# A change to a kernel

A Trainium2 kernel in Tile. Each change is traced through the code before it is run; then its result is given, and at the end why.

## The inputs

From the reference program:

~~~python
kernel_name = 'mk_macaron_d1_jaxref_r4_edfe48'
_drawn_inputs = setup_inputs
def setup_inputs(seed: int=0):
    np.random.seed(seed)
    _w = jnp.asarray
    def _L0_attn_setup():
        import jax, jax.numpy as jnp
        import numpy as np
        B, T, D = (2, 512, 256)
        H = 16
        HD = D // H
        WINDOW = 128
        N_GLOBAL = 1
        SCALE = 1.0 / np.sqrt(HD)
        def _attend_mask(T):
            idx = jnp.arange(T)
            dist = jnp.abs(idx[:, None] - idx[None, :])
            attend = dist <= WINDOW
            glb = idx < N_GLOBAL
            attend = attend | glb[:, None] | glb[None, :]
            return attend
        key = jax.random.key(seed)
        ks = jax.random.split(key, 5)
        scale_w = 1.0 / np.sqrt(D)
        return {'x': jax.random.normal(ks[0], (B, T, D), dtype=jnp.float32), 'Wq': jax.random.normal(ks[1], (D, D), dtype=jnp.float32) * scale_w, 'Wk': jax.random.normal(ks[2], (D, D), dtype=jnp.float32) * scale_w, 'Wv': jax.random.normal(ks[3], (D, D), dtype=jnp.float32) * scale_w, 'Wo': jax.random.normal(ks[4], (D, D), dtype=jnp.float32) * scale_w}
    _L0_attn_in = _L0_attn_setup()
    def _L0_ffn_setup():
        import jax, jax.numpy as jnp
        import numpy as np
        CAPACITY_FACTOR = 1.25
        key = jax.random.key(seed)
        ks = jax.random.split(key, 6)
        B, S, H, E = (4, 1024, 256, 8)
        scale = 1.0 / np.sqrt(H)
        return {'tokens': jax.random.normal(ks[0], (B, S, H), dtype=jnp.float32), 'gate_w': jax.random.normal(ks[1], (E, H), dtype=jnp.float32) * scale, 'w1': jax.random.normal(ks[2], (E, H, H), dtype=jnp.float32) * scale, 'b1': jax.random.normal(ks[3], (E, H), dtype=jnp.float32) * 0.01, 'w2': jax.random.normal(ks[4], (E, H, H), dtype=jnp.float32) * scale, 'b2': jax.random.normal(ks[5], (E, H), dtype=jnp.float32) * 0.01}
    _L0_ffn_in = _L0_ffn_setup()
    _d = {'L0_attn_x': _L0_attn_in['x'], 'L0_attn_Wq': _L0_attn_in['Wq'], 'L0_attn_Wk': _L0_attn_in['Wk'], 'L0_attn_Wv': _L0_attn_in['Wv'], 'L0_attn_Wo': _L0_attn_in['Wo'], 'L0_ffn_gate_w': _L0_ffn_in['gate_w'], 'L0_ffn_w1': _L0_ffn_in['w1'], 'L0_ffn_b1': _L0_ffn_in['b1'], 'L0_ffn_w2': _L0_ffn_in['w2'], 'L0_ffn_b2': _L0_ffn_in['b2']}
    _x0 = _d['L0_attn_x']
    _d['L0_attn_x'] = jax.random.normal(jax.random.fold_in(jax.random.key(seed), 1), (4, 2048, 256), dtype=_x0.dtype)
    del _x0
    return _d
def setup_inputs(seed=0):
    import zlib
    import numpy as np
    out = dict(_drawn_inputs(seed))
    spreads = {}
    factors = {}
    for name, (base, spread) in spreads.items():
        noise = np.random.default_rng([zlib.crc32(name.encode()), seed]).standard_normal(out[name].shape)
        drawn = base * np.exp(spread * noise) if base else spread * noise
        out[name] = jnp.asarray(drawn.astype(out[name].dtype))
    for name, factor in factors.items():
        out[name] = (out[name] * factor).astype(out[name].dtype)
    return out
~~~

## The kernel

This version passes the check below. Parts that the changes do not touch are left out, as marked.

~~~python
from contextlib import ExitStack
import numpy as np
import concourse.bass as bass
import concourse.tile as tile
from concourse import mybir
from concourse.bass import ds
from concourse._compat import with_exitstack
F32 = mybir.dt.float32
F32R = mybir.dt.float32r
I32 = mybir.dt.int32
AF = mybir.ActivationFunctionType
ALU = mybir.AluOpType
AX = mybir.AxisListType
ET = mybir.EngineType
PSUM = bass.MemoryType.PSUM
P = 128
D = 256
H = 16
HD = 16
E = 8
WIN = 128
EPS = 1e-5
SCALE = 0.25
NEG = -1.0e30
ALL = (ET.PE, ET.DVE, ET.Activation, ET.Pool, ET.SP)
C_ID = 0
# ... lines 27 to 32 left out
def constants():
# ... lines 34 to 37 left out
    for h in range(2):
        for j in range(H):
            c[:, C_BD + h * H + j] = (j == 8 * h + p // HD)
    c[:, C_REV:C_REV + E] = E - np.arange(E)
    c[:, C_HM:C_HM + H] = (p[:, None] % H == np.arange(H)[None])
# ... lines 43 to 48 left out
def macaron(ctx: ExitStack, tc: tile.TileContext, x, wq, wk, wqT, wkT, wvT, woT,
            gT, w1T, b1, w2T, b2, cst, out):
    nc = tc.nc
    N = x.shape[0]
    T = 2048
    B = N // T
    NT = N // P
    NCH = N // 512
    CAP = int(1.25 * N / E)
    qD = tc.dram_tile([B * 2 * D, T], F32, name="qD")
    kD = tc.dram_tile([B * 2 * D, T], F32, name="kD")
    qp = tc.dram_tile([B * D, T], F32, name="qp")
# ... lines 61 to 67 stand in the diff
    cs = keep.tile([P, C_N], F32, name="cs")
    nc.sync.dma_start(cs, cst)
    ident = cs[:, C_ID:C_ID + P]
    ones = cs[:, C_ONE:C_ONE + P]
    bdm = cs[:, C_BD:C_BD + 32].rearrange("p (h j) -> p h j", h=2)
# ... lines 73 to 84 stand in the diff
        nc.vector.tensor_tensor(out=l_, in0=src, in1=h_, op=ALU.subtract)
    def kview(w):
        return w.rearrange("(k p) n -> p k n", p=P)
    def layernorm(pool, xt, nt, parts=P, tag=""):
        st = pool.tile([parts, nt, 6], F32, name="st" + tag)
        mv = pool.tile([parts, nt, 2], F32, name="mv" + tag)
        for t in range(nt):
            nc.vector.bn_stats(out=st[:, t, :], in_=xt[:, t, :])
        for t in range(nt):
            nc.vector.bn_aggr(out=mv[:, t, :], in_=st[:, t, :])
        ve = pool.tile([parts, nt], F32, name="ve" + tag)
        r = pool.tile([parts, nt], F32, name="r" + tag)
        tm = pool.tile([parts, nt], F32, name="tm" + tag)
        nc.vector.tensor_scalar(out=ve, in0=mv[:, :, 1], scalar1=EPS, scalar2=None, op0=ALU.add)
        nc.scalar.activation(tm, ve, AF.Ln)
        nc.scalar.activation(r, tm, AF.Exp, scale=-0.5)
        nc.vector.tensor_tensor(out=tm, in0=r, in1=r, op=ALU.mult)
# ... lines 102 to 108 stand in the diff
        return xh
    def mm3(out_, lh, ll, rh, rl, start, stop):
        nc.tensor.matmul(out_, lh, rh, start=start, stop=False)
        nc.tensor.matmul(out_, lh, rl, start=False, stop=False)
        nc.tensor.matmul(out_, ll, rh, start=False, stop=stop)
    class Proj:
        def __init__(self, stack, redo):
            self.redo = redo
            sfx = "r" if redo else ""
            self.w = w = stack.enter_context(tc.tile_pool(name="pw" + sfx, bufs=1))
            self.s = stack.enter_context(tc.tile_pool(name="ps" + sfx, bufs=2))
            self.pp = stack.enter_context(tc.tile_pool(name="pp" + sfx, bufs=1, space=PSUM))
            self.pv = stack.enter_context(tc.tile_pool(name="pv" + sfx, bufs=2, space=PSUM))
            self.pq = stack.enter_context(tc.tile_pool(name="pq" + sfx, bufs=3 if redo else 4, space=PSUM))
            nb = 1 if redo else B
# ... lines 124 to 127 left out
            self.wf = wf = w.tile([P, 2, 776], F32, name="wf")
            wn = w.tile([P, 2, 512], F32, name="wn")
            x0 = w.tile([B, 1, D], F32, name="x0")
            src = x1 if redo else x
            nc.sync.dma_start(x0[:, 0, :], src.rearrange("(b t) d -> b t d", b=B)[:, 0, :])
# ... lines 133 to 142 left out
            pt = self.pq.tile([P, 512], F32, name="qk")
# ... lines 144 to 147 left out
            pr = self.pq.tile([P, 512], F32, name="qk")
# ... lines 149 to 159 left out
            ah = w.tile([P, B, 2, 32], F32R, name="ah")
            al = w.tile([P, B, 2, 32], F32R, name="al")
# ... lines 162 to 175 left out
            else:
                for b in range(B):
                    nc.sync.dma_start(aD[b * P:(b + 1) * P, 0:64], f32(ah[:, b]).rearrange("p k n -> p (k n)"))
                    nc.sync.dma_start(aD[b * P:(b + 1) * P, 64:128], f32(al[:, b]).rearrange("p k n -> p (k n)"))
# ... lines 180 to 183 left out
        def chunk(self, b, cc):
            redo = self.redo
            s = self.s
            tok = ds(b * T + cc * 512, 512)
            crow = ds(b * (4 * P) + cc * P, P)
            cols = ds(cc * 512, 512)
            vb = 0 if redo else b
            xt = s.tile([P, 4, D], F32, name="xt")
            src = x1 if redo else x
            nc.sync.dma_start(xt, src[tok, :].rearrange("(t p) d -> p t d", p=P))
            if not redo:
                nc.gpsimd.dma_start(x1[tok, :].rearrange("(t p) d -> p t d", p=P), xt)
            xh = layernorm(s, xt, 4)
            px = self.pp.tile([P, 2, 512], F32, name="px")
            for t in range(4):
                for k in range(2):
                    nc.tensor.transpose(px[:, k, t * P:(t + 1) * P], xh[:, t, k * P:(k + 1) * P], ident)
            xT_h = s.tile([P, 2, 512], F32R, name="xT_h")
            xT_l = s.tile([P, 2, 512], F32R, name="xT_l")
# ... lines 203 to 211 stand in the diff
                    tk = slice(t * P, (t + 1) * P)
# ... lines 213 to 219 stand in the diff
            for m in range(4):
                pq = self.pq.tile([P, 512], F32, name="qk")
                for k in range(2):
                    mk = slice(m * P, (m + 1) * P)
                    mm3(pq, self.qk_h[:, k, mk], self.qk_l[:, k, mk], xT_h[:, k, :], xT_l[:, k, :],
                        k == 0, k == 1)
                th = s.tile([P, 512], F32R, name="th", bufs=3)
                tl = s.tile([P, 512], F32R, name="tl", bufs=3)
                split(th, tl, pq)
                dst = (qD if m < 2 else kD).rearrange("(b h l d) t -> b l h d t", h=H, l=2, d=HD)
                hs = slice(8 * (m % 2), 8 * (m % 2) + 8)
                for l, tt in enumerate((th, tl)):
                    nc.sync.dma_start(dst[ds(b, 1), l, hs, :, cols], f32(tt))
                if m < 2:
                    tp = s.tile([P, 16, 32], F32, name="tp")
                    nc.gpsimd.tensor_copy(tp, f32(th).rearrange("p (g i) -> p i g", i=16))
                    nc.sync.dma_start(qp[ds(b * D + m * P, P), cols], tp.rearrange("p i g -> p (i g)"))
    def route(pool, psum, lg, name):
        bc = lambda a: a.unsqueeze(2).to_broadcast([P, NT, E])
        bce = lambda a: a.unsqueeze(1).to_broadcast([P, NT, E])
        red = pool.tile([P, NT], F32, name="red")
        pr = pool.tile([P, NT, E], F32, name="pr")
        wt = pool.tile([P, NT, E], F32, name="wt")
        t0 = pool.tile([P, NT, E], F32, name="t0")
        o1 = pool.tile([P, NT, E], F32, name="o1")
        TT = nc.vector.tensor_tensor
        TR = nc.vector.tensor_reduce
        TR(out=red, in_=lg, op=ALU.max, axis=AX.X)
        TT(out=pr, in0=lg, in1=bc(red), op=ALU.subtract)
        nc.scalar.activation(pr, pr, AF.Exp)
        TR(out=red, in_=pr, op=ALU.add, axis=AX.X)
        nc.vector.reciprocal(red, red)
        TT(out=pr, in0=pr, in1=bc(red), op=ALU.mult)
        for k in range(2):
            src = pr if k == 0 else wt
            TR(out=red, in_=src, op=ALU.max, axis=AX.X)
            TT(out=t0, in0=src, in1=bc(red), op=ALU.is_ge)
            TT(out=t0, in0=t0, in1=bce(rev), op=ALU.mult)
            TR(out=red, in_=t0, op=ALU.max, axis=AX.X)
            TT(out=t0 if k else o1, in0=t0, in1=bc(red), op=ALU.is_equal)
            if k == 0:
                nc.vector.scalar_tensor_tensor(out=wt, in0=o1, scalar=-4.0, in1=pr, op0=ALU.mult, op1=ALU.add)
        TT(out=o1, in0=o1, in1=t0, op=ALU.add)
        TT(out=wt, in0=pr, in1=o1, op=ALU.mult)
        cnt = pool.tile([P, E], F32, name="cnt")
        TR(out=cnt, in_=o1.rearrange("p t e -> p e t"), op=ALU.add, axis=AX.X)
        pc = psum.tile([P, E], F32, name="pc")
        nc.tensor.matmul(pc, ones, cnt, start=True, stop=True)
        kp = pool.tile([P, E], F32, name="kp")
        nc.vector.tensor_scalar(out=kp, in0=pc, scalar1=float(CAP), scalar2=None, op0=ALU.is_le)
        fl = pool.tile([1, 1], I32, name="fl")
        TR(out=fl, in_=kp[0:1, :], op=ALU.max, axis=AX.X)
        v = nc.values_load(fl[0:1, 0:1], engines=ALL, min_val=0, max_val=1,
                           skip_runtime_bounds_check_because="a comparison's result, 0 or 1")
        return v, wt, kp
    def ffn(wt, kp, src, dst):
        with ExitStack() as st:
            w = st.enter_context(tc.tile_pool(name="fw", bufs=1))
            s = st.enter_context(tc.tile_pool(name="fs", bufs=1))
            ps = st.enter_context(tc.tile_pool(name="fp", bufs=2, space=PSUM))
# ... lines 280 to 292 left out
            with tc.For_i(0, NT, 1) as i:
# ... lines 294 to 297 left out
                xh = layernorm(s, acc, 1, tag="f")
                px = ps.tile([P, 2, P], F32, name="fx")
                for k in range(2):
                    nc.tensor.transpose(px[:, k, :], xh[:, 0, k * P:(k + 1) * P], ident)
                xT = s.tile([P, 2, P], F32, name="fxT")
                nc.vector.tensor_copy(xT, px)
                for e in range(E):
# ... lines 305 to 310 left out
                                             start=(k == 0), stop=(k == 1))
                        nc.scalar.activation(z[:, f, :], ph[:, f, :], AF.Identity, bias=b1s[:, e, f:f + 1])
                    nc.scalar.activation(ez, z, AF.Exp, scale=-1.0)
                    nc.vector.tensor_scalar(out=ez, in0=ez, scalar1=1.0, scalar2=None, op0=ALU.add)
                    nc.vector.reciprocal(ez, ez)
                    nc.vector.tensor_tensor(out=z, in0=z, in1=ez, op=ALU.mult)
                    py = ps.tile([P, D], F32, name="fy")
                    for k in range(2):
                        nc.tensor.matmul(py, z[:, k, :], w2s[:, e, k, :], start=(k == 0), stop=False)
                    nc.tensor.matmul(py, ones[0:1, :], b2s[:, e, :], start=False, stop=True)
# ... lines 321 to 326 stand in the diff
            pj.chunk(c // 4, c % 4)
# ... lines 328 to 338 stand in the diff
                pj = Proj(st2, True)
                with tc.For_i(0, B, 1) as ib:
                    pj.batch(ib)
                    with tc.For_i(0, 4, 1) as ic:
# ... lines 343 to 369 stand in the diff
        mx_tiles = {}
        ef = {}
        def load_khm(hh, qc):
            b, hf = divmod(hh, 2)
            lo, hi = max(0, 512 * qc - P), min(T, 512 * qc + 640)
            t_ = b2_.tile([P, 768], F32R, name="khm")
            src = kD.rearrange("(b h l d) t -> b l h d t", h=H, l=2, d=HD)[b, 0, 8 * hf:8 * hf + 8, :, lo:hi]
            nc.sync.dma_start(f32(t_[:, lo - (512 * qc - P):hi - (512 * qc - P)]), src)
            kh_tiles[hh, qc] = t_
        def load_bd(hh, sc):
            b, hf = divmod(hh, 2)
            t_ = bd_t[sc % 3]
            src = qp[b * D + hf * P:b * D + (hf + 1) * P, :].rearrange("r (c i g) -> r c i g", c=4, g=32)
            g0 = 16 * (sc % 2)
            for j in range(8):
                r = slice(j * HD, (j + 1) * HD)
                nc.sync.dma_start(f32(t_[r, r, :]), src[r, sc // 2, :, g0:g0 + 16])
        def max_group(hh, g):
            if g == 0:
                load_khm(hh, 0)
                load_bd(hh, 0)
                load_bd(hh, 1)
            if g % 16 == 0 and g // 16 + 2 < 8:
                load_bd(hh, g // 16 + 2)
            if g % 32 == 8 and g < 96:
# ... lines 395 to 440 stand in the diff
            vb = b2_.tile([P, D], F32, name="v0b")
            nc.gpsimd.dma_start(vb, vD[b * 4 * P:b * 4 * P + 1, 0:D].to_broadcast([P, D]))
            v0[b] = vb
            TR = nc.vector.tensor_reduce
            TT = nc.vector.tensor_tensor
            m1 = b2_.tile([P, H], F32, name="m1")
            TR(out=m1, in_=sq[:, b].rearrange("p t h -> p h t"), op=ALU.max, axis=AX.X)
            px = p_x.tile([P, 512], F32, name="px")
            nc.tensor.transpose(px[0:H, 0:P], m1, ident)
            m2 = b2_.tile([H, 1], F32, name="m2")
            TR(out=m2, in_=px[0:H, 0:P], op=ALU.max, axis=AX.X)
            dg = b2_.tile([H, H], F32, name="dg")
            nc.vector.tensor_scalar(out=dg, in0=ident[0:H, 0:H], scalar1=m2, scalar2=None, op0=ALU.mult)
            px = p_x.tile([P, 512], F32, name="px")
            nc.tensor.matmul(px[:, 0:H], ones[0:H, :], dg, start=True, stop=True)
            p0 = b2_.tile([P, 16, H], F32, name="p0", bufs=1)
            TT(out=p0, in0=sq[:, b], in1=px[:, 0:H].unsqueeze(1).to_broadcast([P, 16, H]), op=ALU.subtract)
            nc.scalar.activation(p0, p0, AF.Exp, scale=SCALE)
            TR(out=m1, in_=p0.rearrange("p t h -> p h t"), op=ALU.add, axis=AX.X)
            px = p_x.tile([P, 512], F32, name="px")
# ... lines 461 to 483 stand in the diff
            b, u = divmod(U, 4)
            kt = kp_t[sq_]
            cols = slice(1024 * sq_, 1024 * sq_ + 1024)
            for pr in range(2):
                for s in range(2):
                    r = (b * H + 4 * u + 2 * pr + s) * 32
                    q = 64 * s
                    nc.sync.dma_start(f32(kt[q:q + 32, pr, :]), kD[r:r + 32, cols])
                    nc.sync.dma_start(f32(kt[q + 32:q + 48, pr, :]), kD[r:r + 16, cols])
# ... lines 493 to 499 stand in the diff
                    q = 64 * s
                    nc.sync.dma_start(f32(qt[q:q + 16, pr, :]), qD[r:r + 16, :])
                    nc.sync.dma_start(f32(qt[q + 16:q + 48, pr, :]), qD[r:r + 32, :])
            units[U] = qt
        def load_v(b, c):
            nc.gpsimd.dma_start(vt_t[c][:, :, 0:HD, :].rearrange("p t d h -> p t (d h)"),
                                vD[(4 * b + c) * P:(4 * b + c + 1) * P, :].rearrange("p (t n) -> p t n", t=4))
        def load_m(U):
            b, u = divmod(U, 4)
            qt = f32(units[U])
            for pr in range(2):
                r = b * H + 4 * u + 2 * pr
                nc.sync.dma_start(bass.AP(qt.tensor, qt.offset + 48 * 2 * T + pr * T, [[64 * 2 * T, 2], [1, T]]),
                                  mD[r:r + 2, :])
        pt_tiles = {}
        pv_tiles = {}
        aq = {}
        def scores(U, kb, heads):
            kt = kp_of[U, kb // 8]
            qt = units[U]
            k0 = P * (kb % 8)
            q0 = max(0, P * (kb - 1))
            q1 = min(T, P * (kb + 2))
# ... lines 523 to 536 stand in the diff
            if kb > 0:
                nc.gpsimd.affine_select(out=pt[:, :, 0:P], in_=pt[:, :, 0:P], pattern=[[0, 4], [1, P]],
                                        compare_op=ALU.is_ge, fill=0.0, base=0, channel_multiplier=-1)
            if kb < 15:
                nc.gpsimd.affine_select(out=pt[:, :, 2 * P:3 * P], in_=pt[:, :, 2 * P:3 * P],
                                        pattern=[[0, 4], [-1, P]],
                                        compare_op=ALU.is_ge, fill=0.0, base=0, channel_multiplier=1)
        def values(U, kb):
            pt = pt_tiles.pop(kb)
            vt = vt_t[kb // 4]
            u = U % 4
            q0 = max(0, P * (kb - 1))
            q1 = min(T, P * (kb + 2))
            while q0 < q1:
                qb = q0 // 512
                e = min(q1, 512 * (qb + 1))
                first = kb == max(0, 4 * qb - 1)
                last = kb == min(15, 4 * qb + 4)
                if first:
                    pvt = p_v.tile([P, 512], F32, name="pv")
                    pv_tiles[qb] = pvt
                pv = pv_tiles[qb]
                c0 = q0 - P * (kb - 1)
                for h in range(4):
                    nc.tensor.matmul(pv[32 * h:32 * h + 32, q0 - 512 * qb:e - 512 * qb],
                                     vt[:, kb % 4, :, 4 * u + h], pt[:, h, c0:c0 + e - q0],
                                     start=first, stop=last, skip_group_check=True,
                                     tile_position=(0, 32 * h))
                if last:
                    norm(U, qb)
                q0 = e
# ... lines 568 to 574 stand in the diff
                aq[b, qb] = at
            at = aq[b, qb]
            def body():
                px = p_x.tile([P, 512], F32, name="px")
                for t in range(4):
                    nc.tensor.transpose(px[:, t * P:(t + 1) * P], ps_[:, t * P:(t + 1) * P], ident)
                pxv = px.rearrange("p (t h e) -> p t h e", t=4, h=4)
                e_ = ef[b, qb]
                sl = slice(4 * u, 4 * u + 4)
                TT = nc.vector.tensor_tensor
                lt = b2_.tile([P, 4, 4], F32, name="lt")
                TT(out=lt, in0=pxv[:, :, :, 16], in1=e_[:, :, 0, sl], op=ALU.mult)
                TT(out=lt, in0=lt, in1=e_[:, :, 1, sl], op=ALU.add)
                nc.vector.reciprocal(lt, lt)
                TT(out=e_[:, :, :, sl], in0=e_[:, :, :, sl], in1=lt.unsqueeze(2).to_broadcast([P, 4, 2, 4]),
                   op=ALU.mult)
                bc = lambda a: a.unsqueeze(3).to_broadcast([P, 4, 4, HD])
                TT(out=at[:, :, sl, :], in0=pxv[:, :, :, 0:HD], in1=bc(e_[:, :, 0, sl]), op=ALU.mult)
                tmp = b2_.tile([P, 4, 4, HD], F32, name="tmp")
                vb = v0[b].rearrange("p (e h) -> p h e", e=HD)[:, sl, :]
                nc.gpsimd.tensor_tensor(out=tmp, in0=vb.unsqueeze(1).to_broadcast([P, 4, 4, HD]),
                                        in1=bc(e_[:, :, 1, sl]), op=ALU.mult)
# ... lines 597 to 604 stand in the diff
            def s1():
                at = aq[b, qb].rearrange("p t h e -> p t (h e)")
                if qb == 0 and tp == 0:
                    nc.vector.tensor_copy(aq[b, qb][0:1, 0], o0[b].rearrange("p (e h) -> p h e", e=HD))
                px = p_x.tile([P, 512], F32, name="px")
                pxv = px.rearrange("p (t k n) -> p t k n", t=2, k=2)
                for t in range(2):
                    for k in range(2):
                        nc.tensor.transpose(pxv[:, t, k, :], at[:, 2 * tp + t, k * P:(k + 1) * P], ident)
                ah = b2_.tile([P, 2, 2, P], F32R, name="ah")
                al = b2_.tile([P, 2, 2, P], F32R, name="al")
                split(ah, al, pxv)
                xr = b2_.tile([P, 2, D], F32, name="xr", bufs=1)
                nc.sync.dma_start(xr, x1[tok:tok + 256, :].rearrange("(t p) d -> p t d", p=P))
                stt.update(ah=ah, al=al, xr=xr)
            def s2():
                px = p_x.tile([P, 512], F32, name="px")
                for t in range(2):
# ... lines 623 to 629 stand in the diff
            def s3():
                px = p_x.tile([P, 512], F32, name="px")
                pxv = px.rearrange("p (t k n) -> p t k n", t=2, k=2)
                for t in range(2):
                    for k in range(2):
# ... lines 635 to 651 stand in the diff
        load_q(0)
        for g in range(NG):
            max_group(0, g)
# ... lines 655 to 682 stand in the diff
                    load_q(U + 1)
                    load_k(U + 1, 0)
                if kb == 15 and U + 1 < NU:
                    load_m(U + 1)
# ... lines 687 to 699 stand in the diff
        v, wt, kp = route(rp, rps, LG2, "2")
        with tc.If(v > 0):
            ffn(wt, kp, out, out)
_INS = ['x', 'wq', 'wk', 'wqT', 'wkT', 'wvT', 'woT', 'gT', 'w1T', 'b1', 'w2T', 'b2', 'cst']
def layouts(i):
    a = {k: np.asarray(v) for k, v in i.items()}
    x = a['L0_attn_x']
    d = {
        'x': x.reshape(-1, x.shape[-1]),
        'wq': a['L0_attn_Wq'], 'wk': a['L0_attn_Wk'],
        'wqT': a['L0_attn_Wq'].T, 'wkT': a['L0_attn_Wk'].T,
        'wvT': a['L0_attn_Wv'].T, 'woT': a['L0_attn_Wo'].T,
        'gT': a['L0_ffn_gate_w'].T,
        'w1T': a['L0_ffn_w1'].transpose(0, 2, 1),
        'w2T': a['L0_ffn_w2'].transpose(0, 2, 1),
        'b1': a['L0_ffn_b1'].reshape(E, 2, P).transpose(2, 0, 1),
# ... lines 716 to 719 left out
def kernel(**inputs):
# ... lines 721 to 726 left out
    for name in _INS:
        a = arrays_in[name]
        arrays[f"in_{name}_dram"] = a
        args.append(nc.dram_tensor(f"in_{name}_dram", a.shape, mybir.dt.from_np(a.dtype), kind="ExternalInput").ap())
    args.append(nc.dram_tensor("out_0_dram", (shape[0] * shape[1], shape[2]), F32, kind="ExternalOutput").ap())
# ... lines 732 to 735 left out
~~~

## The check

Each version is built for the chip and then run in the instruction-level simulator with its race detector on. The run must end, and the outputs must be finite and agree with the reference within bounds. A version can fail by a data race, a semaphore race, a deadlock, NaN or inf, wrong values, a read of memory that it has not written, or a refusal by the build. The simulator fills memory that was never written with NaN and refuses most reads of bytes that still belong to an earlier tile. Tile gives a tile its slot at its first write; tiles of one tag take their slots in the order in which the code first writes them, while other ready work may be reordered; a deadlock over slots is found when the kernel is built.

## Change 1, to the kernel above

~~~diff
--- before.py
+++ after.py
@@ -61,7 +61,7 @@
     vD = tc.dram_tile([NCH * P, 4 * D], F32, name="vD")
     x1 = tc.dram_tile([N, D], F32, name="x1")
     mD = tc.dram_tile([B * H, T], F32, name="mD")
-    gD = tc.dram_tile([NCH * P, 160], F32, name="gD")
+    gD = tc.dram_tile([NCH * P, 128], F32, name="gD")
     aD = tc.dram_tile([B * P, 128], F32, name="aD")
     wD = tc.dram_tile([NT * P, E], F32, name="wD")
     keep = ctx.enter_context(tc.tile_pool(name="keep", bufs=1))
@@ -73,12 +73,12 @@
     rev = cs[:, C_REV:C_REV + E]
     band = cs[:, C_BAND:C_BAND + 272]
     hm = cs[:, C_HM:C_HM + H]
-    gsm = keep.tile([P, NT, 40], F32, name="gsm")
+    gsm = keep.tile([P, NT, 32], F32, name="gsm")
     LG2 = keep.tile([P, NT, E], F32, name="LG2")
     wo_h = keep.tile([P, 2, D], F32R, name="wo_h")
     wo_l = keep.tile([P, 2, D], F32R, name="wo_l")
-    gw_h = keep.tile([P, 2, E], F32R, name="gw_h")
-    gw_l = keep.tile([P, 2, E], F32R, name="gw_l")
+    gw2 = keep.tile([P, 2, 2 * E], F32R, name="gw2")
+    gwz = keep.tile([P, 2, 2 * E], F32R, name="gwz")
     f32 = lambda a: a.bitcast(F32)
     def split(h_, l_, src):
         nc.scalar.copy(h_, src)
@@ -102,7 +102,7 @@
         nc.vector.tensor_tensor(out=tm, in0=tm, in1=ve, op=ALU.mult)
         nc.vector.tensor_scalar(out=tm, in0=tm, scalar1=-0.5, scalar2=1.5, op0=ALU.mult, op1=ALU.add)
         nc.vector.tensor_tensor(out=r, in0=r, in1=tm, op=ALU.mult)
-        xh = pool.tile([parts, nt, D], F32, name="xh" + tag)
+        xh = pool.tile([parts, nt, D], F32, name="xh" + tag, bufs=1 if tag else None)
         for t in range(nt):
             nc.vector.tensor_scalar(out=xh[:, t, :], in0=xt[:, t, :], scalar1=mv[:, t, 0:1],
                                     scalar2=r[:, t:t + 1], op0=ALU.subtract, op1=ALU.mult)
@@ -203,9 +203,10 @@
             split(xT_h, xT_l, px)
             vst = s.tile([P, 4, HD, H], F32, name="vst")
             if redo:
-                gs = s.tile([P, 4, 40], F32, name="gs")
+                gs = s.tile([P, 4, 32], F32, name="gs")
             else:
                 gs = gsm[:, 4 * (4 * b + cc):4 * (4 * b + cc) + 4, :]
+                lg = lg1[:, 4 * (4 * b + cc):4 * (4 * b + cc) + 4, :]
             for t in range(4):
                 pv = self.pv.tile([P, 512], F32, name="pv")
                 for k in range(2):
@@ -213,7 +214,11 @@
                     mm3(pv[:, 0:296], xT_h[:, k, tk], xT_l[:, k, tk], self.vm_h[:, vb, k, :],
                         self.vm_l[:, vb, k, :], k == 0, k == 1)
                 nc.scalar.copy(vst[:, t].rearrange("p d h -> p h d"), pv[:, 0:256].rearrange("p (h d) -> p h d", d=HD))
-                nc.vector.tensor_copy(gs[:, t, :], pv[:, 256:296])
+                if redo:
+                    nc.vector.tensor_copy(gs[:, t, :], pv[:, 264:296])
+                else:
+                    nc.vector.tensor_copy(lg[:, t, :], pv[:, 256:264])
+                    nc.vector.tensor_copy(gs[:, t, :], pv[:, 264:296])
             nc.sync.dma_start(vD[crow, :], vst.rearrange("p t d h -> p (t d h)"))
             if redo:
                 nc.sync.dma_start(gD[crow, :], gs.rearrange("p t n -> p (t n)"))
@@ -321,6 +326,10 @@
                     nc.vector.scalar_tensor_tensor(out=acc[:, 0, :], in0=py, scalar=wti[:, e:e + 1],
                                                    in1=acc[:, 0, :], op0=ALU.mult, op1=ALU.add)
                 nc.sync.dma_start(dst[ds(i * P, P), :], acc[:, 0, :])
+    TABLES = "natural_log_exp_and_others"
+    nc.scalar.preload_act_table_set(TABLES)
+    lgp = ExitStack()
+    lg1 = lgp.enter_context(tc.tile_pool(name="lgp", bufs=1)).tile([P, NT, E], F32, name="lg1")
     with ExitStack() as st:
         pj = Proj(st, False)
         for c in range(NCH):
@@ -328,11 +337,13 @@
         wof = pj.w.tile([P, 2, D], F32, name="wof")
         nc.sync.dma_start(wof, kview(woT))
         split(wo_h, wo_l, wof)
-        split(gw_h, gw_l, pj.wf[:, :, 768:776])
+        nc.vector.memset(f32(gwz), 0.0)
+        split(gw2[:, :, 0:E], gw2[:, :, E:2 * E], pj.wf[:, :, 768:776])
+        nc.scalar.copy(gwz[:, :, 0:E], pj.wf[:, :, 768:776])
     with ExitStack() as st:
         rp = st.enter_context(tc.tile_pool(name="rp", bufs=1))
         rps = st.enter_context(tc.tile_pool(name="rps", bufs=1, space=PSUM))
-        v, wt, kp = route(rp, rps, gsm[:, :, 0:E], "1")
+        v, wt, kp = route(rp, rps, lg1, "1")
         with tc.If(v > 0):
             ffn(wt, kp, x1, x1)
             with ExitStack() as st2:
@@ -343,27 +354,31 @@
                         pj.chunk(ib, ic)
             nc.sync.dma_start(gsm.rearrange("p (c t) n -> p c (t n)", t=4),
                               gD.rearrange("(c p) n -> p c n", p=P))
+    lgp.close()
+    nc.scalar.preload_act_table_set(TABLES)
     with ExitStack() as st:
         bp = st.enter_context(tc.tile_pool(name="bp", bufs=1))
         b2_ = st.enter_context(tc.tile_pool(name="b2_", bufs=2))
         b3_ = st.enter_context(tc.tile_pool(name="b3_", bufs=3))
         p_s = st.enter_context(tc.tile_pool(name="p_s", bufs=3, space=PSUM))
         p_v = st.enter_context(tc.tile_pool(name="p_v", bufs=2, space=PSUM))
-        p_m = st.enter_context(tc.tile_pool(name="p_m", bufs=2, space=PSUM))
-        p_x = st.enter_context(tc.tile_pool(name="p_x", bufs=1, space=PSUM))
+        p_x = st.enter_context(tc.tile_pool(name="p_x", bufs=3, space=PSUM))
         NH = 2 * B
         NG = T // 16
         kp_t = [bp.tile([P, 2, 1024], F32R, name=f"kp{i}") for i in range(2)]
+        qt_t = [bp.tile([P, 2, T], F32R, name=f"qt{i}") for i in range(2)]
         bd_t = [bp.tile([P, P, 16], F32R, name=f"bd{i}") for i in range(3)]
         vt_t = [bp.tile([P, 4, 32, H], F32, name=f"vt{i}") for i in range(4)]
         for t_ in kp_t:
             nc.vector.memset(f32(t_), 1.0)
+        for t_ in qt_t:
+            nc.vector.memset(f32(t_), 0.0)
         for t_ in bd_t:
             nc.gpsimd.memset(f32(t_), 0.0)
         for t_ in vt_t:
             nc.vector.memset(t_[:, :, HD:2 * HD, :], 1.0)
-        s0 = gsm[:, :, 24:40].rearrange("p (b t) h -> p b t h", b=B)
-        sq = gsm[:, :, 8:24].rearrange("p (b t) h -> p b t h", b=B)
+        s0 = gsm[:, :, 16:32].rearrange("p (b t) h -> p b t h", b=B)
+        sq = gsm[:, :, 0:16].rearrange("p (b t) h -> p b t h", b=B)
         nc.vector.memset(s0[:, :, 0, :], NEG)
         nc.vector.memset(s0[0:1, :, 1, :], NEG)
         kh_tiles = {}
@@ -395,46 +410,72 @@
                 load_khm(hh, g // 32 + 1)
             if g % 32 == 0:
                 mxt = b2_.tile([P, 32], F32, name="mx")
-                mx_tiles[hh] = mxt
+                mx_tiles[hh, g // 32] = mxt
             lo = max(0, 16 * g - WIN)
             hi = min(T, 16 * g + 16 + WIN)
             off = lo - (16 * g - WIN)
             n = hi - lo
             k0 = lo - (512 * (g // 32) - P)
-            pm = p_m.tile([P, 512], F32, name="pm")
+            pm = p_x.tile([P, 512], F32, name="px")
             nc.tensor.matmul(pm[:, 0:n], bd_t[g // 16 % 3][:, :, g % 16], kh_tiles[hh, g // 32][:, k0:k0 + n],
                              start=True, stop=True)
             jk = b2_.tile([P, 272], F32, name="jk")
             nc.vector.tensor_tensor_reduce(out=jk[:, 0:n], in0=pm[:, 0:n], in1=band[:, off:off + n], scale=1.0,
                                            scalar=NEG, op0=ALU.add, op1=ALU.max,
-                                           accum_out=mx_tiles[hh][:, g % 32:g % 32 + 1])
+                                           accum_out=mx_tiles[hh, g // 32][:, g % 32:g % 32 + 1])
             if g % 32 == 31:
-                max_finish(hh, g // 32)
+                qc = g // 32
+                def fin1():
+                    max_finish2(hh, qc, max_finish(hh, qc))
+                if hh == 0:
+                    fin1()
+                else:
+                    add_chain([fin1])
         def max_finish(hh, qc):
             b, hf = divmod(hh, 2)
             px = p_x.tile([P, 512], F32, name="px")
-            nc.tensor.transpose(px[0:32, 0:P], mx_tiles[hh], ident)
+            nc.tensor.transpose(px[0:32, 0:P], mx_tiles[hh, qc], ident)
             ng = b2_.tile([32, P], F32R, name="ng")
             nc.scalar.mul(ng, px[0:32, 0:P], -1.0)
             rows = mD[b * H + hf * 8:b * H + hf * 8 + 8, qc * 512:(qc + 1) * 512]
             nc.sync.dma_start(rows.rearrange("h (g i) -> g h i", i=16), f32(ng).rearrange("g (h i) -> g h i", i=16))
+            return rows
+        def max_finish2(hh, qc, rows):
+            b, hf = divmod(hh, 2)
             mr = b2_.tile([8, 512], F32, name="mr", bufs=1)
             nc.sync.dma_start(mr, rows)
-            py = p_x.tile([P, 512], F32, name="px")
-            for t in range(4):
-                nc.tensor.transpose(py[:, t * 8:(t + 1) * 8], mr[:, t * P:(t + 1) * P], ident[0:8, 0:8])
-            if hf == 0:
-                e_ = b2_.tile([P, 4, 2, H], F32, name="ef", bufs=10)
-                ef[b, qc] = e_
-            nm = py[:, 0:32].rearrange("p (t h) -> p t h", t=4)
-            sl = slice(hf * 8, hf * 8 + 8)
-            a = s0[:, b, 4 * qc:4 * qc + 4, sl]
-            e_ = ef[b, qc]
-            mt = b2_.tile([P, 4, 8], F32, name="mt")
-            nc.vector.scalar_tensor_tensor(out=mt, in0=a, scalar=-1.0, in1=nm, op0=ALU.mult, op1=ALU.min)
-            nc.vector.tensor_tensor(out=e_[:, :, 0, sl], in0=mt, in1=nm, op=ALU.subtract)
-            nc.vector.tensor_tensor(out=e_[:, :, 1, sl], in0=mt, in1=a, op=ALU.add)
-            nc.scalar.activation(e_[:, :, :, sl], e_[:, :, :, sl], AF.Exp, scale=SCALE)
+            def f():
+                py = p_x.tile([P, 512], F32, name="px")
+                for t in range(4):
+                    nc.tensor.transpose(py[:, t * 8:(t + 1) * 8], mr[:, t * P:(t + 1) * P], ident[0:8, 0:8])
+                if hf == 0:
+                    e_ = b2_.tile([P, 4, 2, H], F32, name="ef", bufs=10)
+                    ef[b, qc] = e_
+                nm = py[:, 0:32].rearrange("p (t h) -> p t h", t=4)
+                sl = slice(hf * 8, hf * 8 + 8)
+                a = s0[:, b, 4 * qc:4 * qc + 4, sl]
+                e_ = ef[b, qc]
+                mt = b2_.tile([P, 4, 8], F32, name="mt")
+                nc.vector.scalar_tensor_tensor(out=mt, in0=a, scalar=-1.0, in1=nm, op0=ALU.mult, op1=ALU.min)
+                nc.vector.tensor_tensor(out=e_[:, :, 0, sl], in0=mt, in1=nm, op=ALU.subtract)
+                nc.vector.tensor_tensor(out=e_[:, :, 1, sl], in0=mt, in1=a, op=ALU.add)
+                nc.scalar.activation(e_[:, :, :, sl], e_[:, :, :, sl], AF.Exp, scale=SCALE)
+            if hh == 0:
+                f()
+            else:
+                add_chain([f], wait=3)
+        chains = []
+        now = [0]
+        def add_chain(stages, wait=1, gap=2):
+            chains.append([now[0] + wait, list(stages), gap])
+        def run_chain():
+            for ch in chains:
+                if ch[0] <= now[0]:
+                    ch[1].pop(0)()
+                    ch[0] = now[0] + ch[2]
+                    if not ch[1]:
+                        chains.remove(ch)
+                    return
         o0 = {}
         v0 = {}
         def token0(b):
@@ -461,23 +502,34 @@
             nc.tensor.matmul(px[:, 32:32 + H], ones, m1, start=True, stop=True)
             rl = b2_.tile([P, H], F32, name="rl")
             nc.vector.reciprocal(rl, px[:, 32:32 + H])
-            px = p_x.tile([P, 512], F32, name="px")
-            for k in range(2):
-                for t in range(16):
-                    nc.tensor.matmul(px[:, k * H:(k + 1) * H], vt_t[t // 4][:, t % 4, 8 * k:8 * k + 8, :].rearrange("p d h -> p (d h)"), p0[:, t, :],
-                                     start=(t == 0), stop=(t == 15))
-            ot = b2_.tile([P, 2, H], F32, name="ot")
-            TT(out=ot, in0=px[:, 0:32].rearrange("p (k h) -> p k h", k=2),
-               in1=rl.unsqueeze(1).to_broadcast([P, 2, H]), op=ALU.mult)
-            TT(out=ot, in0=ot, in1=hm.unsqueeze(1).to_broadcast([P, 2, H]), op=ALU.mult)
-            oc = b2_.tile([P, 2], F32, name="oc")
-            TR(out=oc, in_=ot, op=ALU.add, axis=AX.X)
-            px = p_x.tile([P, 512], F32, name="px")
-            for k in range(2):
-                nc.tensor.transpose(px[0:1, k * P:(k + 1) * P], oc[:, k:k + 1], ident)
-            orow = b2_.tile([1, D], F32, name="orow")
-            nc.vector.tensor_copy(orow, px[0:1, 0:D])
-            o0[b] = orow
+            hold = {}
+            def part(i):
+                def f():
+                    if i == 0:
+                        px = p_x.tile([P, 512], F32, name="px")
+                        hold[0] = px
+                    px = hold[0]
+                    for t in range(4 * (i % 4), 4 * (i % 4) + 4):
+                        k = i // 4
+                        nc.tensor.matmul(px[:, k * H:(k + 1) * H],
+                                         vt_t[t // 4][:, t % 4, 8 * k:8 * k + 8, :].rearrange("p d h -> p (d h)"),
+                                         p0[:, t, :], start=(t == 0), stop=(t == 15))
+                return f
+            def fin():
+                px = hold[0]
+                ot = b2_.tile([P, 2, H], F32, name="ot")
+                TT(out=ot, in0=px[:, 0:32].rearrange("p (k h) -> p k h", k=2),
+                   in1=rl.unsqueeze(1).to_broadcast([P, 2, H]), op=ALU.mult)
+                TT(out=ot, in0=ot, in1=hm.unsqueeze(1).to_broadcast([P, 2, H]), op=ALU.mult)
+                oc = b2_.tile([P, 2], F32, name="oc")
+                TR(out=oc, in_=ot, op=ALU.add, axis=AX.X)
+                px = p_x.tile([P, 512], F32, name="px")
+                for k in range(2):
+                    nc.tensor.transpose(px[0:1, k * P:(k + 1) * P], oc[:, k:k + 1], ident)
+                orow = b2_.tile([1, D], F32, name="orow")
+                nc.vector.tensor_copy(orow, px[0:1, 0:D])
+                o0[b] = orow
+            add_chain([part(i) for i in range(8)] + [fin], gap=1)
         units = {}
         kp_of = {}
         def load_k(U, sq_):
@@ -493,7 +545,7 @@
             kp_of[U, sq_] = kt
         def load_q(U):
             b, u = divmod(U, 4)
-            qt = b2_.tile([P, 2, T], F32R, name="qp_")
+            qt = qt_t[U % 2]
             for pr in range(2):
                 for s in range(2):
                     r = (b * H + 4 * u + 2 * pr + s) * 32
@@ -523,14 +575,14 @@
             o = q0 - P * (kb - 1)
             n = q1 - q0
             if 0 in heads:
-                ptile = b3_.tile([P, 4, 384], F32, name="pt")
+                ptile = b3_.tile([P, 4, 384], F32, name="pt", bufs=4)
                 pt_tiles[kb] = ptile
             pt = pt_tiles[kb]
             for h in heads:
                 pr, s = divmod(h, 2)
                 ss = p_s.tile([P, 512], F32, name="ss")
-                nc.tensor.matmul(ss[:, 0:n], kt[64 * s:64 * s + 49, pr, k0:k0 + P],
-                                 qt[64 * s:64 * s + 49, pr, q0:q1], start=True, stop=True)
+                nc.tensor.matmul(ss[:, 0:n], kt[64 * s:64 * s + 64, pr, k0:k0 + P],
+                                 qt[64 * s:64 * s + 64, pr, q0:q1], start=True, stop=True)
                 nc.scalar.activation(pt[:, h, o:o + n], ss[:, 0:n], AF.Exp, scale=SCALE)
         def mask(kb):
             pt = pt_tiles[kb]
@@ -568,7 +620,7 @@
         def norm(U, qb):
             b, u = divmod(U, 4)
             pv = pv_tiles.pop(qb)
-            ps_ = b2_.tile([P, 512], F32, name="pvs")
+            ps_ = b2_.tile([P, 512], F32, name="pvs", bufs=1)
             nc.vector.tensor_copy(ps_, pv)
             if u == 0:
                 at = b2_.tile([P, 4, H, HD], F32, name="aq", bufs=5)
@@ -597,8 +649,8 @@
                 nc.gpsimd.tensor_tensor(out=at[:, :, sl, :], in0=at[:, :, sl, :], in1=tmp, op=ALU.add)
                 if u == 3:
                     for tp in range(2):
-                        todo.extend(out_stages(b, qb, tp))
-            todo.append(body)
+                        add_chain(out_stages(b, qb, tp))
+            add_chain([body])
         def out_stages(b, qb, tp):
             tok = b * T + qb * 512 + tp * 256
             stt = {}
@@ -623,7 +675,7 @@
                     for k in range(2):
                         mm3(px[:, t * D:(t + 1) * D], stt["ah"][:, t, k, :], stt["al"][:, t, k, :],
                             wo_h[:, k, :], wo_l[:, k, :], k == 0, k == 1)
-                x2 = b2_.tile([P, 2, D], F32, name="x2")
+                x2 = b2_.tile([P, 2, D], F32, name="x2", bufs=1)
                 nc.vector.tensor_tensor(out=x2, in0=px.rearrange("p (t d) -> p t d", t=2), in1=stt["xr"], op=ALU.add)
                 nc.gpsimd.dma_start(out[tok:tok + 256, :].rearrange("(t p) d -> p t d", p=P), x2)
                 stt["xh"] = layernorm(b2_, x2, 2, tag="o")
@@ -635,17 +687,27 @@
                         nc.tensor.transpose(pxv[:, t, k, :], stt["xh"][:, t, k * P:(k + 1) * P], ident)
                 ah = b2_.tile([P, 2, 2, P], F32R, name="ah")
                 al = b2_.tile([P, 2, 2, P], F32R, name="al")
-                split(ah, al, pxv)
+                split(ah.rearrange("p k t n -> p t k n"), al.rearrange("p k t n -> p t k n"), pxv)
                 stt.update(ah=ah, al=al)
             def s4():
                 px = p_x.tile([P, 512], F32, name="px")
+                for k in range(2):
+                    nc.tensor.matmul(px[0:16, 0:256], gw2[:, k, :], stt["ah"][:, k].rearrange("p t n -> p (t n)"),
+                                     start=(k == 0), stop=False)
+                for k in range(2):
+                    nc.tensor.matmul(px[0:16, 0:256], gwz[:, k, :], stt["al"][:, k].rearrange("p t n -> p (t n)"),
+                                     start=False, stop=(k == 1))
+                gt = b2_.tile([16, 256], F32, name="gt")
+                nc.vector.tensor_copy(gt, px[0:16, 0:256])
+                stt["gt"] = gt
+            def s5():
+                px = p_x.tile([P, 512], F32, name="px")
                 for t in range(2):
-                    for k in range(2):
-                        mm3(px[:, t * E:(t + 1) * E], stt["ah"][:, t, k, :], stt["al"][:, t, k, :],
-                            gw_h[:, k, :], gw_l[:, k, :], k == 0, k == 1)
-                nc.vector.tensor_copy(LG2[:, tok // P:tok // P + 2, :], px[:, 0:2 * E].rearrange("p (t e) -> p t e", e=E))
-            return [s1, s2, s3, s4]
-        todo = []
+                    nc.tensor.transpose(px[:, t * 16:(t + 1) * 16], stt["gt"][:, t * P:(t + 1) * P], ident[0:16, 0:16])
+                nc.vector.tensor_reduce(out=LG2[:, tok // P:tok // P + 2, :],
+                                        in_=px[:, 0:32].rearrange("p (t l e) -> p t e l", t=2, l=2),
+                                        op=ALU.add, axis=AX.X)
+            return [s1, s2, s3, s4, s5]
         for c in range(4):
             load_v(0, c)
         load_k(0, 0)
@@ -655,28 +717,34 @@
         load_m(0)
         token0(0)
         NU = 4 * B
-        pend = None
+        pend = []
         for U in range(NU):
             b, u = divmod(U, 4)
             hh = U // 2
             for kb in range(16):
                 stp = (U % 2) * 16 + kb
-                lo_, hi_ = (min(NG, (stp + i) * NG // 28) for i in (0, 1))
+                lo_, hi_ = (min(NG, (stp + i) * NG // 26) for i in (0, 1))
                 gl = list(range(lo_, hi_)) if hh + 1 < NH else []
-                scores(U, kb, [0, 1])
-                if pend is not None:
-                    values(*pend)
-                for g in gl[:2]:
-                    max_group(hh + 1, g)
-                scores(U, kb, [2, 3])
+                gl = [lambda g=g: max_group(hh + 1, g) for g in gl]
+                scores(U, kb, [0])
+                if gl:
+                    gl.pop(0)()
+                scores(U, kb, [1])
+                if gl:
+                    gl.pop(0)()
+                if len(pend) == 2:
+                    values(*pend.pop(0))
+                scores(U, kb, [2])
+                if gl:
+                    gl.pop(0)()
+                run_chain()
+                scores(U, kb, [3])
                 mask(kb)
-                pend = (U, kb)
-                if todo:
-                    todo.pop(0)()
-                for g in gl[2:]:
-                    max_group(hh + 1, g)
-                if todo and u != 3:
-                    todo.pop(0)()
+                pend.append((U, kb))
+                for g in gl:
+                    g()
+                run_chain()
+                now[0] += 1
                 if kb == 1:
                     load_k(U, 1)
                 if kb == 9 and U + 1 < NU:
@@ -687,13 +755,15 @@
                 if u == 3 and b + 1 < B and kb in (5, 9, 13):
                     load_v(b + 1, kb // 4 - 1)
                 if u == 0 and b > 0:
-                    if kb == 0:
+                    if kb == 2:
                         load_v(b, 3)
-                    if kb == 2:
                         token0(b)
-        values(*pend)
-        while todo:
-            todo.pop(0)()
+        for pd in pend:
+            values(*pd)
+        while chains:
+            run_chain()
+            run_chain()
+            now[0] += 1
     with ExitStack() as st:
         rp = st.enter_context(tc.tile_pool(name="rp2", bufs=1))
         rps = st.enter_context(tc.tile_pool(name="rps2", bufs=1, space=PSUM))
~~~

### Trace

1. Diff in order:
- `gD` 160→128 columns, `gsm` 40→32; `gw_h/gw_l` become `gw2` and `gwz`.
- `xh` with a tag gets bufs=1. Chunk copies the gate logits to `lg1` and 32 columns to `gs`.
- `preload_act_table_set` twice; `lgp` pool opened and closed.
- PSUM: `p_m` removed, `p_x` has 3 slots, and `max_group` uses tag `px`. `qt_t` is fixed, two tiles, zeroed.
- `mx_tiles` keyed by (hh, qc); `max_finish` and `max_finish2` are deferred by `add_chain`.
- token0's matmuls become nine stages. Scores use K=64; `pt` 4 slots, `pvs` and `x2` 1.
- Router stages s3 to s5. Main loop: pace 26, lag of two in `pend`, two `run_chain()` per step, later `load_v(b, 3)`.

2. Gate columns. `pv[:, 256:264]` goes to `lg1` and `264:296` to `gs`. Old 8:24 and 24:40 become 0:16 and 16:32, matching `sq` and `s0`. `gD` rows hold 4·32=128. All `lg1` columns are written over 16 chunks before `route` reads them. Consistent.

3. K=64 scores. Rows 0–47 of `qt` are loaded, row 48 comes from `load_m`, and rows 49–63 stay 0.0 against ones in `kt`. The added products are 0·1=0, so the sum is unchanged. The `qt_t` alternation is ordered by tracked reads.

4. Router. `gw2` rows 0–7 give Wh·xh and rows 8–15 Wl·xh; `gwz` adds Wh·xl to rows 0–7 and zero to 8–15. s5 transposes [16,128] twice and reduces over l. That is the former three-term product. `ah` in s3 is laid out p k t n, which s4 reads. Values hold.

5. PSUM banks: 3+2+3=8, the limit and not past it. In token0, k=0 ends with part 3 before part 4 starts k=1 in the same bank, so the second start clears no open sum.

6. Lag of two. Step kb runs `values(U, kb-2)`. The step with kb=1 ends the previous U, then kb=2 does `load_v(b,3)` and `token0(b)`. For kb=5, 9, 13 the chunks overwritten were last read by values 3, 7, 11, issued earlier in that same step. `pt` has four slots for three live tiles. Closed.

7. Slots under deferral. `mx` is in `b2_` with 2 slots. `mx_tiles[hh, 2]` is first written by the reduce of g=64 (`accum_out`), which needs the slot of `mx_tiles[hh, 0]`. That tile's last reader is the transpose in `max_finish(hh,0)`, which itself first-writes a `px`. Formerly this ran at g=31. Now it is a chain stage. Can the chain run later in the code than g=64? The chain queue must be played.

8. Rule of the queue: `run_chain` runs the first eligible entry in list order, twice per step. Count steps from U=3, kb=0, with hh+1=2. `norm(3,0)` comes at step 6 (values 4). Step 7 runs body0, which adds 0a and 0b. Step 8: both s1. Step 10: both s2. g=127 is at stp 25 (hi=26·128//26=128), step 9, so its fin1 is eligible at 10 and runs at 11 with body1, adding f (eligible 14), then 1a, 1b.
- 12: 0a.s3, 0b.s3. 13: 1a.s1, 1b.s1. 14: 0a.s4, 0b.s4. 15: f, 1a.s2. 16: 0a.s5, 0b.s5.
- `load_m` at step 15 follows the fin1 of step 11, so mD is written first; that part closes.
- 17: 1a.s3, 1b.s2. 18: body2 and body3 (`norm(3,3)` was at step 17), adding 2a, 2b, 3a, 3b. Then token0(1) appends its chain at kb=2 of U=4.

9. U=4 (b=1), steps 19 on:
- 19: 1a.s4, 1b.s3. 20: 2a.s1, 2b.s1. 21: 1a.s5, 1b.s4. 22: 2a.s2, 2b.s2.
- 23: 1b.s5, 3a.s1. 24: 2a.s3, 2b.s3. 25: 3a.s2, 3b.s1. 26: 2a.s4, 2b.s4.
- 27: 3a.s3, 3b.s2. 28: 2a.s5, 2b.s5. 29: 3a.s4, 3b.s3.

Every slot is full with older entries. Meanwhile stp=6 (step 22) covers g=29..33, so g=31 adds fin1 for qc=0 behind the token0 chain and the body of `norm(4,0)`. At step 30 the two slots go to token part 0 and that body; 31 goes to 3a.s5 and 3b.s4. fin1 for qc=0 gets its turn about step 32.

10. When does g=64 come? stp=13 is step 29: lo=13·128//26=64, hi=14·128//26=68. `max_group(3, 64)` is the first `gl` entry, before any `run_chain` of step 29. So in code order the px tiles of g=64, 65, 66 stand ahead of fin1's px for qc=0.

11. Follow it. mx(0) and mx(1) hold both slots. px(64) is filled by its matmul, but its reader must write mx(2), which has no slot. px(65) and px(66) are also read only by reduces into mx(2). These three fill all of `p_x`; any chain px already held drains without adding a slot beyond three. px(67) and then fin1's px wait for a slot, and tiles of one tag are first written in code order, so fin1's transpose cannot overtake. mx(0) is never released. This is a cycle: px(64) → mx(2) → mx(0) → fin1's px → px(64).

12. Does another order escape? token0's held px drains, as its parts need only `p0` and `vt_t`; that frees one slot, taken by the next px in code order, again a blocked `max_group`. The `ah` interleaving (two slots) blocks at most two px at a time near step 13, and 0a.s4 uses the third, so that one does not close a cycle. `mr` and `pvs` with one slot hold no px while waiting.

13. Weighing. The numbers and layouts are sound, and the preload call's details are not printed. The mx/px cycle follows from fixed trace order and does not depend on timing, in the second batch, with a margin of three steps. The forecast is a deadlock over slots, found while the kernel is built.

Verdict before the run: it deadlocks (chance of passing: 10 in 100).

### Result

The version deadlocked.

~~~text
DeadlockException: Deadlock detected!
Tile v0b_14346 (needed by I-14347, InstDMACopy from kernel.py::483) is waiting for a slot of tag 'v0b' (without tag= or offset=, a tile's tag is its name) of pool 'b2_' (bufs=2); all of that tag's slots are held by v0b_10750, v0b_7154.
Tile pvs_7724 (needed by I-7725, InstTensorCopy from kernel.py::624) is waiting for a slot of tag 'pvs' (without tag= or offset=, a tile's tag is its name) of pool 'b2_' (bufs=1); all of that tag's slots are held by pvs_7372.
Tile pv_7923 (needed by I-7924, InstMatmult from kernel.py::613) is waiting for a slot of tag 'pv' (without tag= or offset=, a tile's tag is its name) of pool 'p_v' (bufs=2); all of that tag's slots are held by pv_7317, pv_7610.
Tile pt_8027 (needed by I-8030, InstActivation from kernel.py::586) is waiting for a slot of tag 'pt' (without tag= or offset=, a tile's tag is its name) of pool 'b3_' (bufs=4); all of that tag's slots are held by pt_7765, pt_7848, pt_7895, pt_7960.
Tile ss_8057 (needed by I-8058, InstMatmult from kernel.py::584) is waiting for a slot of tag 'ss' (without tag= or offset=, a tile's tag is its name) of pool 'p_s' (bufs=3); all of that tag's slots are held by ss_8028, ss_8035, ss_8046.
Tile mx_7907 (needed by I-7911, InstCustomDveAnt from kernel.py::423) is waiting for a slot of tag 'mx' (without tag= or offset=, a tile's tag is its name) of pool 'b2_' (bufs=2); all of that tag's slots are held by mx_6951, mx_7434.
Tile px_7935 (needed by I-7936, InstMatmult from kernel.py::695) is waiting for a slot of tag 'px' (without tag= or offset=, a tile's tag is its name) of pool 'p_x' (bufs=3); all of that tag's slots are held by px_7908, px_7915, px_7931.
Tile khm_8850 (needed by I-8851, InstDMACopy from kernel.py::392) is waiting for a slot of tag 'khm' (without tag= or offset=, a tile's tag is its name) of pool 'b2_' (bufs=2); all of that tag's slots are held by khm_7543, khm_8007.
[cut]
~~~

## Trying a fix

Step 11 found this cycle: mx_7907, for g=64 (line 423), waits on mx_6951 and mx_7434, while px_7908, px_7915 and px_7931 block px_7935 (line 695), ahead of fin1. A repair must put `max_finish`'s transpose before g=64 in code; more mx slots would leave it tied to the queue.

~~~diff
--- before.py
+++ after.py
@@ -426,10 +426,5 @@
             if g % 32 == 31:
                 qc = g // 32
-                def fin1():
-                    max_finish2(hh, qc, max_finish(hh, qc))
-                if hh == 0:
-                    fin1()
-                else:
-                    add_chain([fin1])
+                max_finish2(hh, qc, max_finish(hh, qc))
         def max_finish(hh, qc):
             b, hf = divmod(hh, 2)
~~~

Each `mx` is now read by a transpose traced right after its group's last reduce, so the third `mx` waits on nothing later, and `mD` is written before `load_m`. `f` stays deferred by three steps. The single `mr` slot may wait for the previous `f`, but its DMA holds no `px`. The interleaved `ah` stages block at most two `px` tiles. SBUF use does not grow, though it is near the limit; unprinted parts remain a risk. Chance of passing: 82 in 100.

The patched version passed the check.

The pass confirms that with `max_finish` called directly the slot cycle is gone; it does not test the tries' counts for `ah` and `mr` alone, and the patched version was not run on a chip. The patch cures the fault. The try's "must" is too strict: one more `mx` slot would also break the cycle at g=64, though the queue would then have to be played again for the later groups. The patch gives up the deferral of `max_finish` and of the `mr` load for `hh` above 0, while `f` stays in the chain. The one `mr` slot is still freed from that queue by `f`, a place to watch.

## Why change 1 failed

Tiles of one tag are first written in the order in which the code writes them, which is Tile's stated rule. A stage that frees a slot of `mx` and needs a `px` of its own is therefore shut out once as many `px` tiles as the tag has slots, here three, stand before it in the code with readers that wait for that slot. The kernel before the change avoided this by calling `max_finish(hh, g // 32)` directly at the last `g` of each group, and its `max_group` took its PSUM tiles from a pool of their own, `p_m`. The waits on `pvs`, `pv`, `pt`, `ss`, `khm` and `v0b` are likely consequences.

On a chip. The build stops while the instructions are being ordered, so no program exists and nothing reaches a chip.

The trace in hindsight. The forecast was right. Steps 7 to 11 decided it, by playing the chain queue. Recounted, the queue play holds; only two details slip, without effect on the verdict. Step 12 lets a `px` held by token0 drain, but by step 9 token0's part 0 comes at step 30, so at g=64 of step 29 token0(1) holds none. The next `px` in code order after g=66 is that of `s4`, since step 29 puts 3a.s4 first in the queue, and the message names exactly that `s4` matmul as the waiter; step 11 left this `px` out and named px(67) and fin1's. The K=64 scores, the router layout and the eight PSUM banks also stand in the patched version, which passed. The preload call also stands in the patched version.

To carry over. When a consumer that frees a slot is moved into a deferred queue, play the queue step by step and check that it is issued before the producer of the tile beyond the tag's slot count, or that nothing it needs waits on that producer. Include the shared tag that the consumer itself must allocate, here `px`.
